# A change to a kernel

A Trainium2 kernel in Tile for eight cores. Each change is traced through the code before it is run; then its result is given, and at the end why.

## The reference

~~~python
import numpy as np
import jax
import jax.numpy as jnp
def _softmax(x, axis=-1):
    return jax.nn.softmax(x, axis=axis)
def _gelu(x):
    return jax.nn.gelu(x, approximate=True)
def _silu(x):
    return jax.nn.silu(x)
def _sigmoid(x):
    return jax.nn.sigmoid(x)
def _layernorm(x, axis=-1, eps=1e-05):
    m = jnp.mean(x, axis=axis, keepdims=True)
    v = jnp.var(x, axis=axis, keepdims=True)
    return (x - m) / jnp.sqrt(v + eps)
def _scatter_add(tgt, idx, src, axis=0):
    return tgt.at[idx].add(src)
def _segment_sum(src, seg, n):
    return jax.ops.segment_sum(src, seg, n)
kernel_name = 'mk_prb_d1_jaxref_r8_b21353'
def setup_float32(seed: int=0):
    np.random.seed(seed)
    _w = jnp.asarray
    def _L0_attn_setup():
        import jax, jax.numpy as jnp
        import numpy as np
        import math
        N_EMBED = 256
        N_HEAD = 16
        HEAD_DIM = N_EMBED // N_HEAD // 2
        LAYER = 2
        LAMBDA_INIT = 0.8 - 0.6 * math.exp(-0.3 * (LAYER - 1))
        B, T = (2, 256)
        EPS = 1e-05
        def _causal_sdpa(q, k, v):
            Tq = q.shape[2]
            scale = 1.0 / math.sqrt(q.shape[-1])
            scores = jnp.einsum('bhqd,bhkd->bhqk', q, k) * scale
            mask = jnp.tril(jnp.ones((Tq, Tq), dtype=bool))
            scores = jnp.where(mask, scores, -jnp.inf)
            probs = jax.nn.softmax(scores, axis=-1)
            return jnp.einsum('bhqk,bhkv->bhqv', probs, v)
        key = jax.random.key(0)
        ks = jax.random.split(key, 7)
        s = 1.0 / math.sqrt(N_EMBED)
        return {'x': jax.random.normal(ks[0], (B, T, N_EMBED), dtype=jnp.float32), 'Wqkv': jax.random.normal(ks[1], (N_EMBED, 3 * N_EMBED), dtype=jnp.float32) * s, 'Wproj': jax.random.normal(ks[2], (N_EMBED, N_EMBED), dtype=jnp.float32) * s, 'lambda_q1': jax.random.normal(ks[3], (HEAD_DIM,), dtype=jnp.float32) * 0.1, 'lambda_k1': jax.random.normal(ks[4], (HEAD_DIM,), dtype=jnp.float32) * 0.1, 'lambda_q2': jax.random.normal(ks[5], (HEAD_DIM,), dtype=jnp.float32) * 0.1, 'lambda_k2': jax.random.normal(ks[6], (HEAD_DIM,), dtype=jnp.float32) * 0.1}
    _L0_attn_in = _L0_attn_setup()
    def _L0_ffn_setup():
        import jax, jax.numpy as jnp
        import numpy as np
        BF16 = jnp.bfloat16
        E4M3 = jnp.float8_e4m3fn
        FEATURES = 256
        HIDDEN = 1024
        B, S = (4, 256)
        def _qdot(x, w, out_dtype=BF16):
            return jnp.dot(x.astype(E4M3), w.astype(E4M3), preferred_element_type=out_dtype)
        key = jax.random.key(0)
        k1, k2, k3 = jax.random.split(key, 3)
        x = jax.random.normal(k1, (B, S, FEATURES), dtype=BF16)
        w_gating = jax.random.normal(k2, (2, FEATURES, HIDDEN), dtype=jnp.float32) / np.sqrt(FEATURES)
        w_linear = jax.random.normal(k3, (HIDDEN, FEATURES), dtype=jnp.float32) / np.sqrt(HIDDEN)
        return {'x': x, 'w_gating': w_gating, 'w_linear': w_linear}
    _L0_ffn_in = _L0_ffn_setup()
    _d = {'L0_attn_x': _L0_attn_in['x'], 'L0_attn_Wqkv': _L0_attn_in['Wqkv'], 'L0_attn_Wproj': _L0_attn_in['Wproj'], 'L0_attn_lambda_q1': _L0_attn_in['lambda_q1'], 'L0_attn_lambda_k1': _L0_attn_in['lambda_k1'], 'L0_attn_lambda_q2': _L0_attn_in['lambda_q2'], 'L0_attn_lambda_k2': _L0_attn_in['lambda_k2'], 'L0_ffn_w_gating': _L0_ffn_in['w_gating'], 'L0_ffn_w_linear': _L0_ffn_in['w_linear']}
    _x0 = _d['L0_attn_x']
    _d['L0_attn_x'] = jax.random.normal(jax.random.fold_in(jax.random.key(0), 1), (1, 1024, 256), dtype=_x0.dtype)
    del _x0
    return _d
def reference_float32(L0_attn_x, L0_attn_Wqkv, L0_attn_Wproj, L0_attn_lambda_q1, L0_attn_lambda_k1, L0_attn_lambda_q2, L0_attn_lambda_k2, L0_ffn_w_gating, L0_ffn_w_linear):
    def _L0_attn_ref(x, Wqkv, Wproj, lambda_q1, lambda_k1, lambda_q2, lambda_k2):
        import jax, jax.numpy as jnp
        import numpy as np
        import math
        N_EMBED = 256
        N_HEAD = 16
        HEAD_DIM = N_EMBED // N_HEAD // 2
        LAYER = 2
        LAMBDA_INIT = 0.8 - 0.6 * math.exp(-0.3 * (LAYER - 1))
        B, T = (2, 256)
        EPS = 1e-05
        def _causal_sdpa(q, k, v):
            Tq = q.shape[2]
            scale = 1.0 / math.sqrt(q.shape[-1])
            scores = jnp.einsum('bhqd,bhkd->bhqk', q, k) * scale
            mask = jnp.tril(jnp.ones((Tq, Tq), dtype=bool))
            scores = jnp.where(mask, scores, -jnp.inf)
            probs = jax.nn.softmax(scores, axis=-1)
            return jnp.einsum('bhqk,bhkv->bhqv', probs, v)
        Bx, Tx, Cfull = x.shape
        C = Cfull // 2
        qkv = x @ Wqkv
        q1, k1, q2, k2, v = jnp.split(qkv, [C, 2 * C, 3 * C, 4 * C], axis=-1)
        def heads(t, d):
            return t.reshape(Bx, Tx, N_HEAD, d).transpose(0, 2, 1, 3)
        q1, k1, q2, k2 = (heads(t, HEAD_DIM) for t in (q1, k1, q2, k2))
        v = heads(v, 2 * HEAD_DIM)
        lam = jnp.exp(jnp.dot(lambda_q1, lambda_k1)) - jnp.exp(jnp.dot(lambda_q2, lambda_k2)) + LAMBDA_INIT
        A1 = _causal_sdpa(q1, k1, v)
        A2 = _causal_sdpa(q2, k2, v)
        diff = A1 - lam * A2
        rms = jnp.sqrt(jnp.mean(diff * diff, axis=-1, keepdims=True) + EPS)
        diff = diff / rms
        diff = (1.0 - LAMBDA_INIT) * diff
        out = diff.transpose(0, 2, 1, 3).reshape(Bx, Tx, Cfull)
        return out @ Wproj
    def _L0_ffn_ref(x, w_gating, w_linear):
        import jax, jax.numpy as jnp
        import numpy as np
        BF16 = jnp.bfloat16
        E4M3 = jnp.float8_e4m3fn
        FEATURES = 256
        HIDDEN = 1024
        B, S = (4, 256)
        def _qdot(x, w, out_dtype=BF16):
            return jnp.dot(x.astype(E4M3), w.astype(E4M3), preferred_element_type=out_dtype)
        ff_gate = _qdot(x, w_gating[0])
        gate_value = jax.nn.gelu(ff_gate)
        ff1 = _qdot(x, w_gating[1])
        activations = gate_value * ff1
        outputs = _qdot(activations, w_linear)
        return outputs
    x = L0_attn_x
    xn = _layernorm(x, axis=-1)
    x = x + _L0_attn_ref(xn, L0_attn_Wqkv, L0_attn_Wproj, L0_attn_lambda_q1, L0_attn_lambda_k1, L0_attn_lambda_q2, L0_attn_lambda_k2) + _L0_ffn_ref(xn, L0_ffn_w_gating, L0_ffn_w_linear)
    return x
_drawn_inputs = setup_float32
def setup_float32(seed=0):
    import zlib
    import numpy as np
    out = dict(_drawn_inputs(seed))
    spreads = {}
    factors = {'L0_attn_lambda_k1': 41.885, 'L0_attn_lambda_q2': 6.881, 'L0_attn_lambda_k2': 4.014}
    for name, (base, spread) in spreads.items():
        noise = np.random.default_rng([zlib.crc32(name.encode()), seed]).standard_normal(out[name].shape)
        drawn = base * np.exp(spread * noise) if base else spread * noise
        out[name] = jnp.asarray(drawn.astype(out[name].dtype))
    for name, factor in factors.items():
        out[name] = (out[name] * factor).astype(out[name].dtype)
    return out
def setup_inputs():
    return {k: jnp.asarray(v).astype(jnp.bfloat16) for k, v in setup_float32(0).items()}
def reference(**inputs):
    out = reference_float32(**{k: v.astype(jnp.float32) for k, v in inputs.items()})
    return jax.tree.map(lambda v: v.astype(jnp.bfloat16), out)
~~~

## The kernel

This version passes the check below.

~~~python
import math
import concourse.bass as bass
from concourse import mybir
BF = mybir.dt.bfloat16
F32 = mybir.dt.float32
U16 = mybir.dt.uint16
U32 = mybir.dt.uint32
ACT = mybir.ActivationFunctionType
OP = mybir.AluOpType
AX = mybir.AxisListType
LAMBDA_INIT = 0.8 - 0.6 * math.exp(-0.3 * (2 - 1))
EPS = 1e-5
ALL8 = ("core_a", "core_b", "hbm")
C_GELU = math.sqrt(2.0 / math.pi)
TMIN = 2.0 ** -6
SC = 1.0 / math.sqrt(8.0)
KR = 1.0 / (1.0 - LAMBDA_INIT) ** 2
def max_guarded(nc, tc, cp, wp, pp, every_x, wqkv_sb, wproj_sb, every_y, nlam, nhalf, ident, out):
    V = nc.vector
    G = nc.gpsimd
    dnf = cp.tile([128, 8, 256], BF, name="dnf")
    w_h = cp.tile([128, 2, 2, 8], BF, name="w_h")
    wv_h = cp.tile([128, 2, 16], BF, name="wv_h")
    qk_h = cp.tile([8, 2, 1024], BF, name="qk_h")
    v_h = cp.tile([128, 8, 16], BF, name="v_h")
    a_t = cp.tile([128, 8, 16], F32, name="a_t")
    a_h = cp.tile([128, 2, 8, 16], F32, name="a_h")
    df = cp.tile([128, 8, 16], F32, name="dfg")
    sq = cp.tile([128, 8, 16], F32, name="sqg")
    ss = cp.tile([128, 8], F32, name="ssg")
    rr = cp.tile([128, 8], F32, name="rrg")
    dn_h = cp.tile([128, 8, 16], BF, name="dn_h")
    dn_i = cp.tile([128, 256], BF, name="dn_i")
    fo_i = cp.tile([128, 256], F32, name="fo_i")
    pfa = cp.tile([128, 8, 256], F32, name="pfa")
    foa = cp.tile([128, 8, 256], BF, name="foa")
    with tc.For_i(0, 16, 1) as h:
        for c in range(2):
            G.tensor_copy(out=wv_h[:, c, :], in_=wqkv_sb[:, c, bass.ds(h * 16 + 512, 16)])
        pv = pp.tile([128, 8, 16], F32, name="pv", tag="A", bufs=1)
        for r in range(8):
            for c in range(2):
                nc.tensor.matmul(pv[:, r, :], lhsT=every_x[:, r, c, :], rhs=wv_h[:, c, :], start=(c == 0), stop=(c == 1))
        V.tensor_copy(out=v_h[:], in_=pv[:])
        with tc.For_i(0, 2, 1) as t:
            for c in range(2):
                for k in range(2):
                    G.tensor_copy(out=w_h[:, c, k, :], in_=wqkv_sb[:, c, bass.ds(h * 8 + t * 256 + k * 128, 8)])
            for k in range(2):
                ps = pp.tile([8, 1024], F32, name="ps", tag="S", bufs=3)
                for n in range(2):
                    for c in range(2):
                        nc.tensor.matmul(ps[:, n * 512:(n + 1) * 512], lhsT=w_h[:, c, k, :], rhs=every_x[:, 4 * n:4 * n + 4, c, :],
                                         start=(c == 0), stop=(c == 1))
                V.tensor_copy(out=qk_h[:, k, :], in_=ps[:])
            for i in range(8):
                w = (i + 1) * 128
                ps = pp.tile([128, 1024], F32, name="ps", tag="S", bufs=3)
                for c0 in range(0, w, 512):
                    c1 = min(w, c0 + 512)
                    nc.tensor.matmul(ps[:, c0:c1], lhsT=qk_h[:, 0, i * 128:w], rhs=qk_h[:, 1, c0:c1], start=True, stop=True)
                sc = wp.tile([128, 1024], F32, name="sc", tag="sc", bufs=2)
                nc.scalar.copy(out=sc[:, 0:w], in_=ps[:, 0:w])
                G.affine_select(out=sc[:, i * 128:w], in_=sc[:, i * 128:w], compare_op=OP.is_ge, fill=-3.0e38,
                                base=0, pattern=[[-1, 128]], channel_multiplier=1)
                mx = wp.tile([128, 1], F32, name="mx", tag="mx", bufs=2)
                V.tensor_reduce(out=mx[:], in_=sc[:, 0:w], axis=AX.X, op=OP.max)
                nm = wp.tile([128, 1], F32, name="nm", tag="nm", bufs=2)
                V.tensor_scalar(out=nm[:], in0=mx[:], scalar1=-SC, scalar2=None, op0=OP.mult)
                pe = wp.tile([128, 1024], BF, name="pe", tag="pe", bufs=2)
                nc.scalar.activation(out=pe[:, 0:w], in_=sc[:, 0:w], func=ACT.Exp, scale=SC, bias=nm[:])
                den = wp.tile([128, 1], F32, name="den", tag="den", bufs=2)
                V.reduce_sum(out=den[:], in_=pe[:, 0:w], axis=AX.X)
                V.reciprocal(out=den[:], in_=den[:])
                pt = pp.tile([128, 8, 128], BF, name="ptg", tag="B", bufs=1)
                for j in range(i + 1):
                    nc.tensor.transpose(out=pt[:, j, :], in_=pe[:, j * 128:(j + 1) * 128], identity=ident[:])
                ptg = wp.tile([128, 8, 128], BF, name="pts", tag="pts", bufs=2)
                V.tensor_copy(out=ptg[:, 0:i + 1, :], in_=pt[:, 0:i + 1, :])
                ao = pp.tile([128, 16], F32, name="ao", tag="A", bufs=1)
                for j in range(i + 1):
                    nc.tensor.matmul(ao[:], lhsT=ptg[:, j, :], rhs=v_h[:, j, :], start=(j == 0), stop=(j == i))
                V.tensor_scalar(out=a_t[:, i, :], in0=ao[:], scalar1=den[:], scalar2=None, op0=OP.mult)
            G.tensor_copy(out=a_h[:, bass.ds(t, 1), :, :], in_=a_t[:].unsqueeze(1))
        V.scalar_tensor_tensor(out=df[:], in0=a_h[:, 1], scalar=nlam[:], in1=a_h[:, 0], op0=OP.mult, op1=OP.add)
        V.tensor_tensor(out=sq[:], in0=df[:], in1=df[:], op=OP.mult)
        V.reduce_sum(out=ss[:], in_=sq[:], axis=AX.X)
        V.tensor_scalar(out=ss[:], in0=ss[:], scalar1=KR / 16.0, scalar2=KR * EPS, op0=OP.mult, op1=OP.add)
        G.tensor_tensor(out=rr[:], in0=ss[:], in1=nhalf[:, 0:8], op=OP.pow)
        V.tensor_tensor(out=dn_h[:], in0=df[:], in1=rr[:].unsqueeze(2).to_broadcast([128, 8, 16]), op=OP.mult)
        G.tensor_copy(out=dnf[:, :, bass.ds(h * 16, 16)], in_=dn_h[:])
    with tc.For_i(0, 8, 1) as i:
        G.tensor_copy(out=dn_i[:].unsqueeze(1), in_=dnf[:, bass.ds(i, 1), :])
        pd = pp.tile([128, 2, 128], BF, name="pdg", tag="B", bufs=1)
        for c in range(2):
            nc.tensor.transpose(out=pd[:, c, :], in_=dn_i[:, c * 128:(c + 1) * 128], identity=ident[:])
        dT = wp.tile([128, 2, 128], BF, name="dTg", tag="dTg", bufs=2)
        V.tensor_copy(out=dT[:], in_=pd[:])
        pf = pp.tile([128, 256], F32, name="pfg", tag="A", bufs=1)
        for c in range(2):
            nc.tensor.matmul(pf[:], lhsT=dT[:, c, :], rhs=wproj_sb[:, c, :], start=(c == 0), stop=(c == 1))
        V.tensor_copy(out=fo_i[:], in_=pf[:])
        G.tensor_copy(out=pfa[:, bass.ds(i, 1), :], in_=fo_i[:].unsqueeze(1))
    V.tensor_tensor(out=foa[:], in0=pfa[:], in1=every_y[:], op=OP.add)
    nc.sync.dma_start(out=out[0].rearrange("(n p) f -> p n f", p=128), in_=foa[:])
def input_shard_spec():
    return {
        "L0_attn_x": (None, ALL8, None),
        "L0_ffn_w_gating": (None, None, ALL8),
        "L0_ffn_w_linear": (ALL8, None),
    }
def kernel(tc, ins, outs):
    nc = tc.nc
    x = ins["L0_attn_x"]
    wqkv = ins["L0_attn_Wqkv"]
    wproj = ins["L0_attn_Wproj"]
    wg = ins["L0_ffn_w_gating"]
    wl = ins["L0_ffn_w_linear"]
    out = outs[0]
    with (
        tc.sbuf_pool(name="cst", bufs=1) as cp,
        tc.sbuf_pool(name="wrk", bufs=3) as wp,
        tc.psum_pool(name="ps", bufs=2) as pp,
    ):
        V = nc.vector
        G = nc.gpsimd
        x_sb = cp.tile([128, 256], BF, name="x_sb")
        nc.sync.dma_start(out=x_sb[:], in_=x[0])
        wqkv_sb = cp.tile([128, 2, 768], BF, name="wqkv_sb")
        wqkv_v = wqkv.rearrange("(t p) f -> p t f", p=128)
        nc.scalar.dma_start(out=wqkv_sb[:, :, 0:512], in_=wqkv_v[:, :, 0:512])
        nc.sync.dma_start(out=wqkv_sb[:, :, 512:768], in_=wqkv_v[:, :, 512:768])
        wcat = cp.tile([128, 768], BF, name="wcat")
        nc.sync.dma_start(
            out=wcat[:, 0:512].rearrange("p (g t f) -> p g t f", g=2, t=2),
            in_=wg.rearrange("g (t p) f -> p g t f", p=128),
        )
        nc.sync.dma_start(out=wcat[:, 512:768], in_=wl[:, :])
        lam_sb = cp.tile([128, 4, 8], BF, name="lam_sb")
        for i, nm in enumerate(["L0_attn_lambda_q1", "L0_attn_lambda_q2", "L0_attn_lambda_k1", "L0_attn_lambda_k2"]):
            nc.sync.dma_start(out=lam_sb[:, i, :], in_=ins[nm][:].partition_broadcast(128))
        wproj_sb = cp.tile([128, 2, 256], BF, name="wproj_sb")
        nc.sync.dma_start(out=wproj_sb[:], in_=wproj.rearrange("(t p) f -> p t f", p=128))
        ident = cp.tile([128, 128], BF, name="ident")
        G.memset(ident[:], 0.0)
        G.affine_select(out=ident[:], in_=ident[:], compare_op=OP.not_equal, fill=1.0,
                        base=0, pattern=[[-1, 128]], channel_multiplier=1)
        nhalf = cp.tile([128, 16], F32, name="nhalf")
        G.memset(nhalf[:], -0.5)
        v_sb = cp.tile([128, 8, 2, 17], BF, name="v_sb")
        wz = cp.tile([128, 512], BF, name="wz")
        V.memset(wz[:], 0.0)
        V.memset(v_sb[:], 1.0)
        epsln = cp.tile([128, 1], F32, name="epsln")
        V.memset(epsln[:], EPS)
        epsr = cp.tile([128, 1], F32, name="epsr")
        V.memset(epsr[:], KR * EPS)
        qkT = cp.tile([128, 2, 1024], BF, name="qkT")
        V.memset(qkT[:], 0.0)
        wga = cp.tile([128, 8, 256], BF, name="wga")
        wua = cp.tile([128, 8, 256], BF, name="wua")
        wda = cp.tile([128, 8, 256], BF, name="wda")
        every_y = cp.tile([128, 8, 256], BF, name="every_y")
        every_x = cp.tile([128, 8, 2, 128], BF, name="every_x")
        recs = cp.tile([128, 32], F32, name="recs")
        ones = cp.tile([128, 1], BF, name="ones")
        V.memset(ones[:], 1.0)
        bad = cp.tile([1, 1], mybir.dt.int32, name="bad")
        oks = cp.tile([1, 8, 32], F32, name="oks")
        groups = [[0, 1, 2, 3], [4, 5], [6, 7]]
        steps = [2, 4, 4, 4, 4, 4, 4, 4, 4, 2]
        dall = [cp.tile([128, len(g) * 2, 128], BF, name=f"dall{i}") for i, g in enumerate(groups)]
        with (
            tc.collective(
                replica_groups=[list(range(8))],
                shared_outs=[qkT[:], v_sb[:], every_x[:], wga[:], wua[:], wda[:], every_y[:]] + [oks[:]] + [d[:] for d in dall],
                sems=8 + len(groups),
            ) as cc,
            tc.manual_schedule(),
        ):
            sqk, sv, sy, sg, su_, sdn, sok, sx = cc.sems[0:8]
            sd = cc.sems[8:]
            def busy(ps, n, times):
                for _ in range(times):
                    nc.tensor.matmul(ps, lhsT=wz[:, 0:128], rhs=wz[:, 0:n], start=True, stop=True)
            jk = pp.tile([128, 512], F32, name="jk", tag="S", bufs=3)
            busy(jk[:], 512, 7)
            st = cp.tile([128, 6], F32, name="st")
            V.bn_stats(out=st[:], in_=x_sb[:])
            mv = cp.tile([128, 2], F32, name="mv")
            V.bn_aggr(out=mv[:], in_=st[:])
            std = cp.tile([128, 1], F32, name="std")
            nc.scalar.activation(out=std[:], in_=mv[:, 1:2], func=ACT.Sqrt, bias=epsln[:])
            warm = cp.tile([128, 1], F32, name="warm")
            nc.scalar.activation(out=warm[:], in_=epsln[:], func=ACT.Exp)
            rstd = cp.tile([128, 1], F32, name="rstd")
            V.reciprocal(out=rstd[:], in_=std[:])
            xnb = cp.tile([128, 256], BF, name="xnb")
            V.tensor_scalar(out=xnb[:], in0=x_sb[:], scalar1=mv[:, 0:1], scalar2=rstd[:],
                            op0=OP.subtract, op1=OP.mult)
            pt = pp.tile([128, 2, 128], BF, name="pt", tag="B", bufs=1)
            for t in range(2):
                nc.tensor.transpose(out=pt[:, t, :], in_=xnb[:, t * 128:(t + 1) * 128], identity=ident[:])
            jk = pp.tile([128, 512], F32, name="jk", tag="S", bufs=3)
            busy(jk[:, 0:128], 128, 3)
            xnT = cp.tile([128, 2, 128], BF, name="xnT")
            V.tensor_copy(out=xnT[:], in_=pt[:])
            qks = cp.tile([128, 4, 128], BF, name="qks")
            pqs = []
            for t in range(2):
                pq = pp.tile([128, 2, 128], F32, name="pq", tag="S", bufs=3)
                for k in range(2):
                    for c in range(2):
                        f0 = (2 * t + k) * 128
                        nc.tensor.matmul(pq[:, k, :], lhsT=wqkv_sb[:, c, f0:f0 + 128], rhs=xnT[:, c, :],
                                         start=(c == 0), stop=(c == 1))
                pqs.append(pq)
            pvv = pp.tile([128, 256], F32, name="pvv", tag="S", bufs=3)
            for c in range(2):
                nc.tensor.matmul(pvv[:], lhsT=xnT[:, c, :], rhs=wqkv_sb[:, c, 512:768], start=(c == 0), stop=(c == 1))
            jk = pp.tile([128, 512], F32, name="jk", tag="S", bufs=3)
            busy(jk[:], 512, 6)
            vs = cp.tile([128, 256], BF, name="vs")
            nc.scalar.copy(out=qks[:, 0:2, :], in_=pqs[0][:])
            nc.scalar.copy(out=vs[:], in_=pvv[:])
            wqe = cp.tile([128, 768], U16, name="wqe")
            wqm = cp.tile([128, 768], BF, name="wqm")
            wqs = cp.tile([128, 768], BF, name="wqs")
            wq8 = cp.tile([128, 768], BF, name="wq8")
            V.tensor_scalar(out=wqe[:], in0=wcat[:].bitcast(U16), scalar1=0x7F80, scalar2=None, op0=OP.bitwise_and)
            V.tensor_scalar(out=wqm[:], in0=wqe[:].bitcast(BF), scalar1=TMIN, scalar2=24.0, op0=OP.max, op1=OP.mult)
            V.tensor_tensor(out=wqs[:], in0=wcat[:], in1=wqm[:], op=OP.add)
            V.tensor_copy(out=qks[:, 2:4, :], in_=pqs[1][:])
            V.tensor_tensor(out=wq8[:], in0=wqs[:], in1=wqm[:], op=OP.subtract)
            for t in range(2):
                for h in range(2):
                    m = 2 * t + h
                    cc.remote_dma_broadcast_einops(qkT[32 * m:32 * m + 8], qks[64 * h:64 * h + 64, 2 * t:2 * t + 2, :],
                                                   remote_sem=sqk, rearrange="R (S d) k b -> S d k (R b)")
            cc.remote_dma_broadcast_einops(v_sb[:, :, :, 0:16], vs[:].rearrange("p (h s d) -> p h s d", h=2, s=8),
                                           remote_sem=sv, rearrange="R p h S d -> S p R h d")
            for q, (wt, sem) in enumerate(((wga, sg), (wua, su_), (wda, sdn))):
                cc.remote_dma_broadcast_einops(wt[:], wq8[:, q * 256:(q + 1) * 256], remote_sem=sem, repeat="R p f -> S p R f")
            cc.remote_dma_broadcast_einops(every_x[:], xnT[:], remote_sem=sx, repeat="R p k f -> S p R k f")
            xn = cp.tile([128, 256], F32, name="xn")
            xe = cp.tile([128, 256], U32, name="xe")
            xm = cp.tile([128, 256], F32, name="xm")
            xs = cp.tile([128, 256], BF, name="xs")
            xq = cp.tile([128, 256], BF, name="xq")
            lp = cp.tile([128, 2, 8], F32, name="lp")
            ls = cp.tile([128, 2], F32, name="ls")
            le = cp.tile([128, 2], F32, name="le")
            nlam = cp.tile([128, 1], F32, name="nlam")
            V.tensor_tensor(out=lp[:], in0=lam_sb[:, 0:2, :], in1=lam_sb[:, 2:4, :], op=OP.mult)
            V.tensor_scalar(out=xn[:], in0=x_sb[:], scalar1=mv[:, 0:1], scalar2=rstd[:],
                            op0=OP.subtract, op1=OP.mult)
            V.reduce_sum(out=ls[:], in_=lp[:], axis=AX.X)
            nc.scalar.activation(out=le[:], in_=ls[:], func=ACT.Exp)
            V.tensor_scalar(out=xe[:], in0=xn[:].bitcast(U32), scalar1=0x7F800000, scalar2=None, op0=OP.bitwise_and)
            V.tensor_tensor(out=nlam[:], in0=le[:, 1:2], in1=le[:, 0:1], op=OP.subtract)
            V.tensor_scalar(out=xm[:], in0=xe[:].bitcast(F32), scalar1=TMIN, scalar2=24.0, op0=OP.max, op1=OP.mult)
            V.tensor_scalar(out=nlam[:], in0=nlam[:], scalar1=-LAMBDA_INIT, scalar2=None, op0=OP.add)
            V.tensor_tensor(out=xs[:], in0=xn[:], in1=xm[:], op=OP.add)
            V.tensor_tensor(out=xq[:], in0=xs[:], in1=xm[:], op=OP.subtract)
            xqT = cp.tile([128, 2, 128], BF, name="xqT")
            cc.wait_inc(sqk, 64, acquire=[qkT[:]])
            blocks = [(i, j) for i in range(8) for j in [i] + list(range(i))]
            cuts = [0]
            for n in steps:
                cuts.append(cuts[-1] + n)
            assert cuts[-1] == len(blocks)
            acc_t = {}
            first = {}
            prs = {}
            def acc_slot(i):
                key = 1 if i >= 6 else 0
                if key not in acc_t:
                    acc_t[key] = pp.tile([128, 8 if key else 24, 17], F32, name=f"acc{key}", tag="A", bufs=1)
                return key, (i - 6 if key else i) * 4
            def scores(k):
                blk = blocks[cuts[k]:cuts[k + 1]]
                sus = [pp.tile([128, 2, 4, 128], F32, name="su", tag="S", bufs=3) for _ in range(2)]
                for bi, (i, j) in enumerate(blk):
                    for p in range(2):
                        for h in range(2):
                            r = 32 * (2 * p + h)
                            nc.tensor.matmul(sus[p][:, h, bi, :], lhsT=qkT[r:r + 32, 1, j * 128:(j + 1) * 128],
                                             rhs=qkT[r:r + 32, 0, i * 128:(i + 1) * 128], start=True, stop=True)
                prs[k] = []
                for p in range(2):
                    nb = len(blk)
                    pr = wp.tile([128, 2, 4, 128], BF, name="pr", tag="pr", bufs=6)
                    nc.scalar.activation(out=pr[:, :, 0:nb, :], in_=sus[p][:, :, 0:nb, :], func=ACT.Exp, scale=SC)
                    for bi, (i, j) in enumerate(blk):
                        if i == j:
                            G.affine_select(out=pr[:, :, bi, :], in_=pr[:, :, bi, :], compare_op=OP.is_ge,
                                            fill=0.0, base=0, pattern=[[0, 2], [1, 128]], channel_multiplier=-1)
                    prs[k].append(pr)
            def values(k, p, tiles=range(8)):
                blk = blocks[cuts[k]:cuts[k + 1]]
                for bi, (i, j) in enumerate(blk):
                    if i not in tiles:
                        continue
                    key, m0 = acc_slot(i)
                    for h in range(2):
                        nc.tensor.matmul(acc_t[key][:, m0 + 2 * p + h, :], lhsT=prs[k][p][:, h, bi, :], rhs=v_sb[:, j, h, :],
                                         start=(key not in first), stop=(j == max(i - 1, 0)), skip_group_check=True)
                        first[key] = True
            def run(*lists):
                lists = [list(x) for x in lists]
                while any(lists):
                    for x in lists:
                        if x:
                            x.pop(0)()
            def norm_ops(gi, tail):
                g = groups[gi]
                n = len(g)
                key, m0 = acc_slot(g[0])
                a = acc_t[key][:, m0:m0 + 4 * n, :]
                rec = recs[:, g[0] * 4:(g[-1] + 1) * 4]
                A = wp.tile([128, n * 4, 16], F32, name="A", tag="A", bufs=2)
                Av = A[:].rearrange("p (n t h) d -> p n t (h d)", n=n, t=2)
                df = wp.tile([128, n * 2, 16], F32, name="df", tag="df", bufs=2)
                sq = wp.tile([128, n * 2, 16], F32, name="sq", tag="sq", bufs=2)
                ss = wp.tile([128, n * 2], F32, name="ss", tag="ss", bufs=2)
                rr = wp.tile([128, n * 2], F32, name="rr", tag="rr", bufs=2)
                rq = wp.tile([128, n * 2], F32, name="rq", tag="rq", bufs=2)
                drr[gi] = (df, rr)
                ops = [
                    lambda: V.reciprocal(out=rec, in_=a[:, :, 16]),
                    lambda: V.tensor_tensor(out=A[:], in0=a[:, :, 0:16],
                                            in1=rec.unsqueeze(2).to_broadcast([128, n * 4, 16]), op=OP.mult),
                    lambda: V.scalar_tensor_tensor(out=df[:].rearrange("p (n h) d -> p n (h d)", n=n), in0=Av[:, :, 1, :],
                                                   scalar=nlam[:], in1=Av[:, :, 0, :], op0=OP.mult, op1=OP.add),
                    lambda: V.tensor_tensor(out=sq[:], in0=df[:], in1=df[:], op=OP.mult),
                    lambda: V.reduce_sum(out=ss[:], in_=sq[:], axis=AX.X),
                ]
                if tail:
                    ops += [
                        lambda: nc.scalar.activation(out=rq[:], in_=ss[:], func=ACT.Sqrt, scale=KR / 16.0, bias=epsr[:]),
                        lambda: V.reciprocal(out=rr[:], in_=rq[:]),
                    ]
                else:
                    def rs():
                        V.tensor_scalar(out=ss[:], in0=ss[:], scalar1=KR / 16.0, scalar2=KR * EPS, op0=OP.mult, op1=OP.add)
                        G.tensor_tensor(out=rr[:], in0=ss[:], in1=nhalf[:, 0:n * 2], op=OP.pow)
                    ops.append(rs)
                return ops
            drr = {}
            def send(gi, tag="B"):
                df, rr = drr[gi]
                n = len(groups[gi])
                dn = wp.tile([128, n * 32], BF, name="dn", tag=f"dn{gi}", bufs=1)
                dT = wp.tile([n * 32, 128], BF, name="dT", tag=f"dT{gi}", bufs=1)
                pd = pp.tile([n * 32, 128], BF, name="pd", tag=tag, bufs=3 if tag == "S" else 1)
                def fin():
                    V.tensor_copy(out=dT[:], in_=pd[:])
                    cc.remote_dma_broadcast_einops(dall[gi][:], dT[:], remote_sem=sd[gi],
                                                   repeat="R (m d) b -> S (R d) m b", sizes={"d": 16})
                eng = V if gi == 2 else G
                return [
                    lambda: eng.tensor_tensor(out=dn[:].rearrange("p (m d) -> p m d", d=16), in0=df[:],
                                            in1=rr[:].unsqueeze(2).to_broadcast([128, n * 2, 16]), op=OP.mult),
                    lambda: nc.tensor.transpose(out=pd[:], in_=dn[:], identity=ident[:]),
                    fin,
                ]
            gu = cp.tile([128, 2, 8, 128], BF, name="gu")
            act = cp.tile([128, 1024], BF, name="act")
            actq = cp.tile([128, 1024], BF, name="actq")
            s1 = cp.tile([128, 1024], BF, name="s1")
            s2 = cp.tile([128, 1024], BF, name="s2")
            th = cp.tile([128, 1024], F32, name="th")
            ge = cp.tile([128, 1024], BF, name="ge")
            ae = cp.tile([128, 1024], U16, name="ae")
            am = cp.tile([128, 1024], BF, name="am")
            asm = cp.tile([128, 1024], BF, name="asm")
            gg = gu[:, 0].rearrange("p a b -> p (a b)")
            uu = gu[:, 1].rearrange("p a b -> p (a b)")
            def ffn_up(g, f):
                pg = pp.tile([128, 4, 128], F32, name="pg", tag="B", bufs=1)
                busy(pg[:].rearrange("p a b -> p (a b)"), 512, 2 if g else 1)
                for hh in range(4):
                    for t in range(2):
                        nc.tensor.matmul(pg[:, hh, :],
                                         lhsT=(wua if g else wga)[:, 4 * f + hh, t * 128:(t + 1) * 128],
                                         rhs=xqT[:, t, :], start=(t == 0), stop=(t == 1))
                dst = gu[:, g, 4 * f:4 * f + 4, :]
                if g == 0:
                    V.tensor_copy(out=dst, in_=pg[:])
                else:
                    V.tensor_scalar(out=dst, in0=pg[:], scalar1=0.5, scalar2=None, op0=OP.mult)
            def gelu_a(f):
                sl = slice(f * 512, (f + 1) * 512)
                return [
                    lambda: V.tensor_tensor(out=s1[:, sl], in0=gg[:, sl], in1=gg[:, sl], op=OP.mult),
                    lambda: V.tensor_scalar(out=s1[:, sl], in0=s1[:, sl], scalar1=0.044715, scalar2=1.0, op0=OP.mult, op1=OP.add),
                    lambda: V.tensor_tensor(out=s2[:, sl], in0=s1[:, sl], in1=gg[:, sl], op=OP.mult),
                    lambda: nc.scalar.activation(out=th[:, sl], in_=s2[:, sl], func=ACT.Tanh, scale=C_GELU),
                ]
            def gelu_b(f):
                sl = slice(f * 512, (f + 1) * 512)
                return [
                    lambda: V.scalar_tensor_tensor(out=ge[:, sl], in0=th[:, sl], scalar=1.0, in1=gg[:, sl], op0=OP.add, op1=OP.mult),
                    lambda: V.tensor_tensor(out=act[:, sl], in0=ge[:, sl], in1=uu[:, sl], op=OP.mult),
                    lambda: V.tensor_scalar(out=ae[:, sl], in0=act[:, sl].bitcast(U16), scalar1=0x7F80, scalar2=None, op0=OP.bitwise_and),
                    lambda: V.tensor_scalar(out=am[:, sl], in0=ae[:, sl].bitcast(BF), scalar1=TMIN, scalar2=24.0, op0=OP.max, op1=OP.mult),
                    lambda: V.tensor_tensor(out=asm[:, sl], in0=act[:, sl], in1=am[:, sl], op=OP.add),
                    lambda: V.tensor_tensor(out=actq[:, sl], in0=asm[:, sl], in1=am[:, sl], op=OP.subtract),
                ]
            pos = []
            def ffn_down(f):
                if f == 0:
                    pos.append(pp.tile([128, 256], F32, name="po", tag="B", bufs=1))
                po = pos[0]
                for k in range(4 * f, 4 * f + 4):
                    nc.tensor.matmul(po[:], lhsT=actq[:, k * 128:(k + 1) * 128], rhs=wda[:, k, :],
                                     start=(k == 0), stop=(k == 7))
            def ffn_fin(filler):
                po = pos[0]
                ff = cp.tile([128, 256], BF, name="ff")
                V.tensor_copy(out=ff[:], in_=po[:])
                filler()
                yy = cp.tile([128, 256], BF, name="yy")
                V.tensor_tensor(out=yy[:], in0=ff[:], in1=x_sb[:], op=OP.add)
                cc.remote_dma_broadcast_einops(every_y[:], yy[:], remote_sem=sy, repeat="R p f -> S p R f")
            fos = [cp.tile([128, len(g), 256], BF, name=f"fo{gi}") for gi, g in enumerate(groups)]
            pfs = {}
            def project(gi, lo, hi):
                n = hi - lo
                pfs[gi, lo] = pp.tile([128, n, 256], F32, name="pf", tag="S", bufs=3)
                for ii in range(n):
                    for h in range(2):
                        nc.tensor.matmul(pfs[gi, lo][:, ii, :], lhsT=dall[gi][:, 2 * (lo + ii) + h, :], rhs=wproj_sb[:, h, :],
                                         start=(h == 0), stop=(h == 1))
            def finish(gi, lo, hi):
                i = groups[gi][lo]
                V.tensor_tensor(out=fos[gi][:, lo:hi, :], in0=pfs[gi, lo][:], in1=every_y[:, i:i + hi - lo, :], op=OP.add)
            def store(gi, eng):
                g = groups[gi]
                eng.dma_start(out=out[0, g[0] * 128:(g[-1] + 1) * 128, :].rearrange("(n p) f -> p n f", p=128), in_=fos[gi][:])
            def spin(times, tag="B"):
                jk = pp.tile([128, 512], F32, name="jk", tag=tag, bufs=3 if tag == "S" else 1)
                busy(jk[:], 512, times)
            def vals(k, tiles=range(8)):
                values(k, 0, tiles)
                values(k, 1, tiles)
            def spin(times, tag="B"):
                jk = pp.tile([128, 512], F32, name="jk", tag=tag, bufs=3 if tag == "S" else 1)
                busy(jk[:], 512, times)
            def vals(k, tiles=range(8)):
                values(k, 0, tiles)
                values(k, 1, tiles)
            scores(0)
            scores(1)
            pt2 = pp.tile([128, 2, 128], BF, name="pt2", tag="B", bufs=1)
            for t in range(2):
                nc.tensor.transpose(out=pt2[:, t, :], in_=xq[:, t * 128:(t + 1) * 128], identity=ident[:])
            V.tensor_copy(out=xqT[:], in_=pt2[:])
            scores(2)
            cc.wait_inc(sg, 16, acquire=[wga[:]])
            ffn_up(0, 0)
            cc.wait_inc(sv, 16, acquire=[v_sb[:]])
            vals(0)
            g0 = gelu_a(0)
            run(g0[:3])
            scores(3)
            g0[3]()
            vals(1)
            ffn_up(0, 1)
            g1 = gelu_a(1)
            scores(4)
            vals(2)
            n0 = norm_ops(0, False)
            run(n0[:2], g1[:2])
            cc.wait_inc(su_, 16, acquire=[wua[:]])
            b0 = gelu_b(0)
            run(g1[2:3], n0[2:3])
            ffn_up(1, 0)
            scores(5)
            g1[3]()
            vals(3)
            run(n0[3:], b0[:2])
            ffn_up(1, 1)
            scores(6)
            vals(4)
            b1 = gelu_b(1)
            run(b0[2:], b1[:2])
            cc.wait_inc(sdn, 16, acquire=[wda[:]])
            t0 = send(0)
            t0[0]()
            spin(2)
            scores(7)
            vals(5, range(6))
            spin(2)
            n1 = norm_ops(1, False)
            run(n1[:2])
            scores(8)
            t0[1]()
            vals(5, [6])
            vals(6)
            run(b1[2:4], n1[2:4])
            t0[2]()
            run(b1[4:], n1[4:])
            t1 = send(1, "S")
            t1[0]()
            vals(7)
            ffn_down(0)
            scores(9)
            ffn_down(1)
            ffn_fin(lambda: None)
            vals(8)
            values(9, 0)
            values(9, 1)
            t1[1]()
            cc.wait_inc(sd[0], 16, acquire=[dall[0][:]])
            project(0, 0, 4)
            spin(3)
            n2 = norm_ops(2, True)
            run(n2[:2])
            t1[2]()
            run(n2[2:])
            t2 = send(2, "B")
            run(t2[:2])
            okc = cp.tile([128, 32], F32, name="okc")
            okq = cp.tile([128, 32], BF, name="okq")
            V.tensor_scalar(out=okc[:], in0=recs[:], scalar1=1e-30, scalar2=1e30, op0=OP.max, op1=OP.min)
            V.tensor_tensor(out=okq[:], in0=okc[:], in1=recs[:], op=OP.is_equal)
            pk = pp.tile([1, 32], F32, name="pk", tag="S", bufs=3)
            nc.tensor.matmul(pk[:], lhsT=ones[:], rhs=okq[:], start=True, stop=True)
            t2[2]()
            cc.wait_inc(sd[1], 16, acquire=[dall[1][:]])
            project(1, 0, 2)
            okn = cp.tile([1, 32], F32, name="okn")
            V.tensor_copy(out=okn[:], in_=pk[:])
            cc.remote_dma_broadcast_einops(oks[:], okn[:], remote_sem=sok, repeat="R p b -> S p R b")
            cc.wait_inc(sy, 16, acquire=[every_y[:]])
            finish(0, 0, 4)
            store(0, nc.sync)
            finish(1, 0, 2)
            store(1, nc.sync)
            cc.wait_inc(sd[2], 16, acquire=[dall[2][:]])
            project(2, 0, 1)
            project(2, 1, 2)
            finish(2, 0, 1)
            finish(2, 1, 2)
            store(2, nc.scalar)
            cc.wait_inc(sx, 16, acquire=[every_x[:]])
            cc.wait_inc(sok, 16, acquire=[oks[:]])
            okt = cp.tile([1, 1], F32, name="okt")
            V.reduce_sum(out=okt[:], in_=oks[:].rearrange("p a b -> p (a b)"), axis=AX.X)
            V.tensor_scalar(out=bad[:], in0=okt[:], scalar1=-1.0, scalar2=32768.0, op0=OP.mult, op1=OP.add)
        nbad = nc.values_load(bad[0:1, 0:1], min_val=0, max_val=32768, skip_runtime_bounds_check_because="a count of flags")
        with tc.If(nbad > 0, preferred_fallthrough_block=False):
            max_guarded(nc, tc, cp, wp, pp, every_x, wqkv_sb, wproj_sb, every_y, nlam, nhalf, ident, out)
~~~

## The check

Each version is built for the chip and then run in the instruction-level simulator with its race detector on. The run must end, and the outputs must be finite and agree with the reference within bounds. A version can fail by a data race, a semaphore race, a deadlock, NaN or inf, wrong values, a read of memory that it has not written, or a refusal by the build. The simulator fills memory that was never written with NaN and refuses most reads of bytes that still belong to an earlier tile. Tile gives a tile its slot at its first write; tiles of one tag take their slots in the order in which the code first writes them, while other ready work may be reordered; a deadlock over slots is found when the kernel is built.

## Change 1, to the kernel above

~~~diff
--- before.py
+++ after.py
@@ -167,7 +167,7 @@
         V.memset(ones[:], 1.0)
         bad = cp.tile([1, 1], mybir.dt.int32, name="bad")
         oks = cp.tile([1, 8, 32], F32, name="oks")
-        groups = [[0, 1, 2, 3], [4, 5], [6, 7]]
+        groups = [[0, 1, 2, 3], [4, 5], [6], [7]]
         steps = [2, 4, 4, 4, 4, 4, 4, 4, 4, 2]
         dall = [cp.tile([128, len(g) * 2, 128], BF, name=f"dall{i}") for i, g in enumerate(groups)]
         with (
@@ -229,8 +229,8 @@
             wq8 = cp.tile([128, 768], BF, name="wq8")
             V.tensor_scalar(out=wqe[:], in0=wcat[:].bitcast(U16), scalar1=0x7F80, scalar2=None, op0=OP.bitwise_and)
             V.tensor_scalar(out=wqm[:], in0=wqe[:].bitcast(BF), scalar1=TMIN, scalar2=24.0, op0=OP.max, op1=OP.mult)
+            V.tensor_copy(out=qks[:, 2:4, :], in_=pqs[1][:])
             V.tensor_tensor(out=wqs[:], in0=wcat[:], in1=wqm[:], op=OP.add)
-            V.tensor_copy(out=qks[:, 2:4, :], in_=pqs[1][:])
             V.tensor_tensor(out=wq8[:], in0=wqs[:], in1=wqm[:], op=OP.subtract)
             for t in range(2):
                 for h in range(2):
@@ -357,7 +357,7 @@
                     V.tensor_copy(out=dT[:], in_=pd[:])
                     cc.remote_dma_broadcast_einops(dall[gi][:], dT[:], remote_sem=sd[gi],
                                                    repeat="R (m d) b -> S (R d) m b", sizes={"d": 16})
-                eng = V if gi == 2 else G
+                eng = V if gi == 3 else G
                 return [
                     lambda: eng.tensor_tensor(out=dn[:].rearrange("p (m d) -> p m d", d=16), in0=df[:],
                                             in1=rr[:].unsqueeze(2).to_broadcast([128, n * 2, 16]), op=OP.mult),
@@ -425,16 +425,22 @@
                 cc.remote_dma_broadcast_einops(every_y[:], yy[:], remote_sem=sy, repeat="R p f -> S p R f")
             fos = [cp.tile([128, len(g), 256], BF, name=f"fo{gi}") for gi, g in enumerate(groups)]
             pfs = {}
-            def project(gi, lo, hi):
-                n = hi - lo
-                pfs[gi, lo] = pp.tile([128, n, 256], F32, name="pf", tag="S", bufs=3)
+            def project(gi):
+                n = len(groups[gi])
+                pfs[gi] = pp.tile([128, n, 256], F32, name="pf", tag="S", bufs=3)
                 for ii in range(n):
                     for h in range(2):
-                        nc.tensor.matmul(pfs[gi, lo][:, ii, :], lhsT=dall[gi][:, 2 * (lo + ii) + h, :], rhs=wproj_sb[:, h, :],
+                        nc.tensor.matmul(pfs[gi][:, ii, :], lhsT=dall[gi][:, 2 * ii + h, :], rhs=wproj_sb[:, h, :],
                                          start=(h == 0), stop=(h == 1))
-            def finish(gi, lo, hi):
-                i = groups[gi][lo]
-                V.tensor_tensor(out=fos[gi][:, lo:hi, :], in0=pfs[gi, lo][:], in1=every_y[:, i:i + hi - lo, :], op=OP.add)
+            def add_y(gi):
+                i, n = groups[gi][0], len(groups[gi])
+                for ii in range(0, n, 2):
+                    m = min(2, n - ii)
+                    nc.tensor.matmul(pfs[gi][:, ii:ii + m, :], lhsT=ident[:], rhs=every_y[:, i + ii:i + ii + m, :],
+                                     start=False, stop=True, skip_group_check=True)
+            def finish(gi):
+                i, n = groups[gi][0], len(groups[gi])
+                V.tensor_tensor(out=fos[gi][:], in0=pfs[gi][:], in1=every_y[:, i:i + n, :], op=OP.add)
             def store(gi, eng):
                 g = groups[gi]
                 eng.dma_start(out=out[0, g[0] * 128:(g[-1] + 1) * 128, :].rearrange("(n p) f -> p n f", p=128), in_=fos[gi][:])
@@ -503,47 +509,58 @@
             run(b1[4:], n1[4:])
             t1 = send(1, "S")
             t1[0]()
-            vals(7)
+            vals(7, [6])
+            n2 = norm_ops(2, False)
+            run(n2[:2])
             ffn_down(0)
             scores(9)
             ffn_down(1)
+            run(n2[2:])
+            t2 = send(2, "S")
+            t2[0]()
             ffn_fin(lambda: None)
+            vals(7, [7])
             vals(8)
             values(9, 0)
             values(9, 1)
             t1[1]()
+            t2[1]()
             cc.wait_inc(sd[0], 16, acquire=[dall[0][:]])
-            project(0, 0, 4)
+            project(0)
             spin(3)
-            n2 = norm_ops(2, True)
-            run(n2[:2])
+            n3 = norm_ops(3, True)
+            run(n3[:2])
             t1[2]()
-            run(n2[2:])
-            t2 = send(2, "B")
-            run(t2[:2])
+            t2[2]()
+            run(n3[2:])
+            t3 = send(3, "B")
+            run(t3[:2])
             okc = cp.tile([128, 32], F32, name="okc")
             okq = cp.tile([128, 32], BF, name="okq")
             V.tensor_scalar(out=okc[:], in0=recs[:], scalar1=1e-30, scalar2=1e30, op0=OP.max, op1=OP.min)
             V.tensor_tensor(out=okq[:], in0=okc[:], in1=recs[:], op=OP.is_equal)
             pk = pp.tile([1, 32], F32, name="pk", tag="S", bufs=3)
             nc.tensor.matmul(pk[:], lhsT=ones[:], rhs=okq[:], start=True, stop=True)
-            t2[2]()
+            t3[2]()
+            cc.wait_inc(sy, 16, acquire=[every_y[:]])
+            add_y(0)
+            nc.scalar.copy(out=fos[0][:], in_=pfs[0][:])
+            store(0, nc.sync)
             cc.wait_inc(sd[1], 16, acquire=[dall[1][:]])
-            project(1, 0, 2)
+            project(1)
+            cc.wait_inc(sd[2], 16, acquire=[dall[2][:]])
+            project(2)
             okn = cp.tile([1, 32], F32, name="okn")
             V.tensor_copy(out=okn[:], in_=pk[:])
             cc.remote_dma_broadcast_einops(oks[:], okn[:], remote_sem=sok, repeat="R p b -> S p R b")
-            cc.wait_inc(sy, 16, acquire=[every_y[:]])
-            finish(0, 0, 4)
-            store(0, nc.sync)
-            finish(1, 0, 2)
+            finish(1)
             store(1, nc.sync)
-            cc.wait_inc(sd[2], 16, acquire=[dall[2][:]])
-            project(2, 0, 1)
-            project(2, 1, 2)
-            finish(2, 0, 1)
-            finish(2, 1, 2)
-            store(2, nc.scalar)
+            finish(2)
+            store(2, nc.sync)
+            cc.wait_inc(sd[3], 16, acquire=[dall[3][:]])
+            project(3)
+            finish(3)
+            store(3, nc.scalar)
             cc.wait_inc(sx, 16, acquire=[every_x[:]])
             cc.wait_inc(sok, 16, acquire=[oks[:]])
             okt = cp.tile([1, 1], F32, name="okt")
~~~

### Trace

1. Hunks in order.
 - `groups` becomes `[[0, 1, 2, 3], [4, 5], [6], [7]]`. This alters the `dall` list, `sems=8 + len(groups)` (now 12), the `dn{gi}`/`dT{gi}` tags and `fos`.
 - The copy `qks[:, 2:4, :]` from `pqs[1]` moves one Vector instruction earlier.
 - `eng = V if gi == 3 else G` moves tile 6's `dn` multiply to GpSimd.
 - `project`/`finish` lose `lo, hi`. A new `add_y` adds `every_y` in PSUM by identity matmuls with `start=False`.
 - The tail is reordered: `vals(7, [6])` and `vals(7, [7])` are split, `n2`/`t2` run earlier and `n3`/`t3` are added. The `sy` wait moves up, and group 0 is finished by `add_y(0)` and `nc.scalar.copy`.

2. Groups and shapes. `dall[2]` and `dall[3]` are [128, 2, 128], together the size of the old third tile. For n = 1, `dT` is [32, 128], and `R (m d) b -> S (R d) m b` with d = 16 gives m = 2 and R·d = 128, which matches. `sd = cc.sems[8:]` holds four semaphores, one per group. Each is waited on once at 16 after one broadcast, the pattern of the other groups.

3. The `qks` copy. Does anything between the two places touch `qks` or `pqs[1]`? Only the `wqs` add stood between, on other tiles, and the broadcasts come afterwards. The move is harmless.

4. Block split. `cuts` are 0, 2, 6, 10, 14, 18, 22, 26, 30, 34, 36. Tile 6 occupies blocks 21–27 and tile 7 blocks 28–35. So k=7 holds (6,4), (6,5), (7,7), (7,0). After `vals(7, [6])` tile 6 is complete, its last j being 5. `n2` then reads `acc1[:, 0:4, :]` and `recs[:, 24:28]`; `n3` reads `acc1[:, 4:8, :]` and `recs[:, 28:32]`. All 32 columns of `recs` are written before `okc` reads them.

5. Is acc1's second half sound after that early read? The only `start=True` in acc1 is the first matmul of `vals(5, [6])`. Tile 7's columns were never written after that clear, so their first matmul overwrites and later ones add. Vector reads change no bits. The Vector read and the later matmuls share a bank, and Tile orders same-bank pairs within a tensor. This closes.

6. `pr` slots, bufs=6. At `scores(9)` the tiles of k = 7 and 8 are live (k=7 still serves `vals(7, [7])`), four tiles; two more make six. The slots taken belong to k=6, whose last reader `vals(6)` precedes. It is exactly enough.

7. Tag "S", three slots of 4096 bytes (two banks each). First writes: two `su` of `scores(9)`, `pd` of t1, `pd` of t2, `pfs[0]`, `pk`, `pfs[1]`, `pfs[2]`, `pfs[3]`.
 - t1's `pd` needs an earlier `su`, freed by its Exp; t2's `pd` and `pfs[0]` follow the two `su` of k=9, also freed by Exp.
 - `pk` takes t1's `pd`, read in `t1[2]()` earlier; `pfs[1]` takes t2's, read in `t2[2]()` earlier.
 - `pfs[2]` needs `pfs[0]` released by the scalar copy, placed before `project(2)`.
 - `pfs[3]` needs `pk` released by the `okn` copy, placed before `project(3)`.
 
 Every release precedes the next taker in the code, so no cycle appears. Tag "B": `po` is freed by the `ff` copy, the `spin(3)` tile has no reader, then t3's `pd`. This is also free of a cycle.

8. Waits across cores. `sy`, awaited before `add_y(0)`, is fed by `ffn_fin`, issued well before. `sd[1]` and `sd[2]` are fed by `t1[2]` and `t2[2]`, before `n3`'s end; `sd[3]` by `t3[2]`, ahead of all three of those waits. No core waits on a send placed after its own wait.

9. Norm tiles. Tags "A", "df", "sq", "ss", "rr" have bufs=2. `n2` reuses `n0`'s slots, whose last reader `t0[0]()` is earlier; `n3` reuses `n1`'s, last read by `t1[0]()`. GpSimd in `t2[0]` reads only SBUF (`df`, `rr`), so the engine rule holds.

10. `add_y(0)` operands. `lhsT=ident[:]` is bf16 [128,128] and `rhs=every_y[:, 0:2, :]` is bf16 of 512 columns, output 512 fp32 = one bank. Legal. The trips are ii = 0 (slots 0–1, first bank) and ii = 2 (slots 2–3, second bank).

11. Do the written-bits let those matmuls add? The new matmul has `start=False`. `project(0)` runs `start=(h == 0)` for each ii:
 - ii=0, h=0: start clears the first bank's bits, writes columns 0–255, sets their bits. h=1 adds.
 - ii=1, h=0: start clears again. By the Trainium skill's PSUM page, a `first_mm` matmul clears the bits of the whole 2 KiB bank on the quadrants written, here all four, whichever columns it writes. Columns 0–255 keep their data but their bits go clear; columns 256–511 get bits set. h=1 adds.
 - ii=2 and ii=3 do the same in the second bank.
 
 State before `add_y`: bits set for slots 1 and 3, clear for slots 0 and 2.

12. Consequence. The page states that a matmul without `first_mm` overwrites where the bit is clear. In `add_y` ii=0, slot 0 becomes `every_y[:, 0]` alone and slot 1 becomes projection plus `every_y[:, 1]`. In ii=2, slot 2 loses its projection and slot 3 is right. Can anything in between set the bits? `spin(3)` writes tag "B", t3's `pd` is in "B", `pk` is in another slot; none touches that bank. The bits stay clear.

13. Size of the error. `nc.scalar.copy(out=fos[0][:], in_=pfs[0][:])` then `store(0, nc.sync)` write rows 0–127 and 256–383 without attention. The missing term is a normalised difference times 1 − LAMBDA_INIT ≈ 0.64, times `Wproj` of scale 1/16 over 256 inputs: about 0.64 per element against an x of about 1. It is finite and large. `nbad` looks only at `recs`, so `max_guarded` does not rewrite the output.

14. The remaining `finish(1)`, `finish(2)`, `finish(3)` add on Vector with one PSUM input each, reading `every_y` slots 4–5, 6 and 7. Those are correct.

15. Weighing. No deadlock, race or illegal operand was found. The clear of the bank's bits in `project(0)` at ii=1 and ii=3 happens in TensorE's program order on every schedule, so tiles 0 and 2 should lose their attention term. The forecast is finite wrong values.

Verdict before the run: it gives wrong values (chance of passing: 4 in 100).

### Result

The version gave wrong values.

~~~text
AssertionError: relative error 2.425681e-01 > 2e-2
assert 0.24256812035979605 < 0.02
~~~

## Trying a fix

Steps 11 to 13 found this fault. The 0.2426 against 2e-2 fits two of eight row tiles, 0 and 2, lacking their attention term. With `add_y(0)` kept, the repair must leave both slots' bits set before it, so `project` may clear each bank only once, at even `ii`.

~~~diff
--- before.py
+++ after.py
@@ -432,5 +432,5 @@
                     for h in range(2):
                         nc.tensor.matmul(pfs[gi][:, ii, :], lhsT=dall[gi][:, 2 * ii + h, :], rhs=wproj_sb[:, h, :],
-                                         start=(h == 0), stop=(h == 1))
+                                         start=(h == 0 and ii % 2 == 0), stop=(h == 1), skip_group_check=True)
             def add_y(gi):
                 i, n = groups[gi][0], len(groups[gi])
~~~

Two slots of 256 fp32 fill one bank. The even slot's first matmul clears it, and the odd slot's first finds its columns clear and overwrites, so `add_y(0)` adds in all four slots. Each bank still begins with a clearing matmul, also in groups 1, 2 and 3. No tile, slot or wait changes. Steps 7 to 9 make a race unlikely. Chance of passing: 93 in 100.

The patched version passed the check.

The pass bears out the cause: with one clear per bank, `add_y(0)` keeps all four tiles' projections in the simulator (the patched version was not run on a chip). The patch cures the fault and keeps both `add_y(0)` and the scalar copy. It gives up the group check on the matmuls of `project`; no run shows whether `skip_group_check=True` was needed there. For group 1 the new start condition was not needed, since `finish(1)` adds on Vector.

## Why change 1 failed

The rule is the Trainium skill's PSUM page: a first matmul clears the bits over the bank and quadrants written, and a matmul without it overwrites where the bit is clear. The same starts stand in the passing kernel. They were harmless there because no later matmul wrote the slots whose bits they cleared before `finish` read them on Vector, which heeds data and not bits.

A chip would be harmed too: the page gives the rule as measured on trn2.

The trace in hindsight. The forecast was right, and by the real cause. Steps 11 and 12 decided it, and they hold. Recounted: tile 6 is blocks 21–27, k=7 holds (6,4), (6,5), (7,7), (7,0), six `pr` tiles are live at `scores(9)`, and 1 − LAMBDA_INIT is 0.6445.

The patched version keeps the block split, the early `n2`, the four groups, the slot order, `add_y(0)` and the scalar copy that releases `pfs[0]`, so its pass bears out the conclusions of steps 4 to 10 for the simulator. Step 7 takes slots in rotation, which is an assumption about placement. Step 8 speaks of waits; `cc.wait_inc` only declares a count that later accesses to the acquired buffers await, which leaves its conclusion standing.

To carry over. When a change adds a `start=False` matmul into a PSUM bank where several groups each opened with a start, replay the bank's written-bits: only columns written by the last start in that bank and quadrant, or by a matmul after it, accumulate, and the others are overwritten.
